# A change to a kernel

A Trainium2 kernel in Tile. Each change is traced through the code before it is run; then its result is given, and at the end why.

## The inputs

From the reference program:

~~~python
kernel_name = 'mk_gnn_preln_d2_gnn_r32_2545f6'
~~~

The reference program's inputs, by name, type and shape:

~~~text
x: float32 [3125, 64]
src: int32 [103125]
dst: int32 [103125]
edge_weight: float32 [103125]
node_vec: float32 [3125]
L0_gnn_w11: float32 [64, 64]
L0_gnn_b11: float32 [64]
L0_gnn_w12: float32 [64, 64]
L0_gnn_b12: float32 [64]
L0_gnn_w21: float32 [64, 128]
L0_gnn_b21: float32 [128]
L0_gnn_w22: float32 [128, 64]
L0_gnn_b22: float32 [64]
L0_gnn_w31: float32 [64, 64]
L0_gnn_b31: float32 [64]
L0_gnn_w32: float32 [64, 64]
L0_gnn_b32: float32 [64]
L1_gnn_init_w: float32 [64, 128]
L1_gnn_init_b: float32 [128]
L1_gnn_te_w1: float32 [128, 128]
L1_gnn_te_b1: float32 [128]
L1_gnn_te_w2: float32 [128, 128]
L1_gnn_te_b2: float32 [128]
L1_gnn_gat_w0: float32 [128, 256]
L1_gnn_att_src0: float32 [8, 32]
L1_gnn_att_dst0: float32 [8, 32]
L1_gnn_gat_b0: float32 [256]
L1_gnn_adj_w0: float32 [128, 256]
L1_gnn_adj_b0: float32 [256]
L1_gnn_bn_g0: float32 [256]
L1_gnn_bn_b0: float32 [256]
L1_gnn_gat_w1: float32 [256, 256]
L1_gnn_att_src1: float32 [8, 32]
L1_gnn_att_dst1: float32 [8, 32]
L1_gnn_gat_b1: float32 [256]
L1_gnn_adj_w1: float32 [256, 256]
L1_gnn_adj_b1: float32 [256]
L1_gnn_bn_g1: float32 [256]
L1_gnn_bn_b1: float32 [256]
L1_gnn_gat_w2: float32 [256, 128]
L1_gnn_att_src2: float32 [8, 16]
L1_gnn_att_dst2: float32 [8, 16]
L1_gnn_gat_b2: float32 [128]
L1_gnn_adj_w2: float32 [256, 128]
L1_gnn_adj_b2: float32 [128]
L1_gnn_bn_g2: float32 [128]
L1_gnn_bn_b2: float32 [128]
L1_gnn_out_w: float32 [128, 64]
L1_gnn_out_b: float32 [64]
~~~

## The kernel

This version passes the check below. Parts that the changes do not touch are left out, as marked.

~~~python
from contextlib import ExitStack
import math
import numpy as np
import concourse.bass as bass
import concourse.tile as tile
from concourse import mybir
from concourse._compat import with_exitstack
F32 = mybir.dt.float32
BF16 = mybir.dt.bfloat16
I32 = mybir.dt.int32
AF = mybir.ActivationFunctionType
ALU = mybir.AluOpType
AX = mybir.AxisListType
PSUM = bass.MemoryType.PSUM
ENG = mybir.EngineType
P = 128
N = 3125
E = 103125
NT = 25
Q = 125
NP = NT * P
D0 = 64
H = 8
LD = 128
GC = 4
GE = GC * P
J = 806
NG = (E + NT * (GE - 1)) // GE
NSLOT = NG * GE
BLK = 512
LN_EPS = 1e-5
BN_EPS = 1e-5
SLOPE = 0.2
GAP = 60.0
NEG = -1e30
CAPS = (64, 44, 42, 40, 39, 38, 37, 36, 36, 35, 34, 34, 33, 33, 32, 31, 31, 30, 30, 29, 28, 27, 26, 25, 23)
CMAX = max(CAPS)
NC = sum(CAPS)
BINS = CMAX + 1
MORE = (44, 24, 22, 21, 20, 19, 18, 17, 17, 16, 16, 15, 15, 14, 14, 13, 13, 13, 12, 11, 11, 10, 10, 8, 7)
RMAX = 48
SHIFT = 10
SG = 8
IN_BLOCKS = "a count of block starts, between 1 and 25, less 1"
def blocks():
    return [(c, min(BLK, NP - c)) for c in range(0, NP, BLK)]
class Base:
    def __init__(self, ctx, tc, ins, out):
        self.tc, self.nc, self.ins, self.out = tc, tc.nc, ins, out
        self.consts = ctx.enter_context(tc.tile_pool(name="consts", bufs=1))
        self.constants()
    def constants(self):
        nc, c = self.nc, self.consts
        self.diff = c.tile([P, P], I32, name="diff")
        nc.gpsimd.iota(self.diff, pattern=[[1, P]], base=0, channel_multiplier=-1)
        self.ident = c.tile([P, P], F32, name="ident")
        nc.vector.tensor_scalar(self.ident, self.diff, 0.0, None, op0=ALU.is_equal)
        self.after = c.tile([P, P], F32, name="after")
        nc.vector.tensor_scalar(self.after, self.diff, 0.0, None, op0=ALU.is_gt)
        self.ones = c.tile([P, P], F32, name="ones")
        nc.vector.memset(self.ones, 1.0)
        self.iota = c.tile([P, P], F32, name="iota")
        nc.gpsimd.iota(self.iota, pattern=[[1, P]], base=0, channel_multiplier=0, allow_small_or_imprecise_dtypes=True)
        self.x = c.tile([P, NT, D0], F32, name="x")
    def weight(self, pool, name, k=1):
        ap = self.ins[name]
        p = ap.shape[0] // k
        t = pool.tile([p, k, ap.shape[1]], F32, name=name)
        self.nc.sync.dma_start(t, ap.rearrange("(k p) f -> p k f", k=k))
        return t
    def column(self, pool, name, k=1):
        ap = self.ins[name]
        t = pool.tile([ap.shape[0] // k, k], F32, name=name)
        with self.nc.allow_non_contiguous_dma(reason="a vector, once"):
            self.nc.scalar.dma_start(t, ap.rearrange("(k p) -> p k", k=k))
        return t
    def row(self, pool, name):
        ap = self.ins[name]
        if len(ap.shape) == 2:
            ap = ap.rearrange("a b -> (a b)")
        t = pool.tile([P, ap.shape[0]], F32, name=name)
        self.nc.scalar.dma_start(t, ap.partition_broadcast(P))
        return t
    def load_x(self):
        nc, x = self.nc, self.ins["x"]
        full = N // P * P
        nc.vector.memset(self.x[:, NT - 1], 0.0)
        nc.scalar.dma_start(self.x[:, : NT - 1], x[:full].rearrange("(t p) d -> p t d", p=P))
        nc.scalar.dma_start(self.x[: N - full, NT - 1], x[full:])
    def norm_relu(self, pool):
        nc = self.nc
        wide = [P, NT, D0]
        m = pool.tile([P, NT], F32, name="ln_m")
        v = pool.tile([P, NT], F32, name="ln_v")
        sq = pool.tile(wide, F32, name="ln_sq")
        nc.vector.reduce_sum(m, self.x, axis=AX.X)
# ... lines 97 to 99 left out
        nc.vector.reduce_sum(v, sq, axis=AX.X)
# ... lines 101 to 105 left out
    def store_rows(self, table, rows, t0, t1):
        self.nc.sync.dma_start(table[t0 * P : t1 * P].rearrange("(t p) d -> p t d", p=P), rows[:, t0:t1])
    def mlp(self, io, acc, weights, F, last, t0, out):
# ... lines 109 to 112 left out
        p1 = ps.tile([F, BLK], F32, name="p1", tag="mm")
        nc.tensor.matmul(p1[:, :w], w1, acc, start=True, stop=True)
        h1 = io.tile([F, BLK], F32, name="gin_h1", bufs=2)
        nc.scalar.activation(h1[:, :w], p1[:, :w], AF.Relu, bias=b1)
        p2 = ps.tile([P, BLK // P, D0], F32, name="p2", tag="mm")
# ... lines 118 to 125 left out
    def embed(self, pool, io, xt):
# ... lines 127 to 129 left out
        b20 = pool.tile([P, 1], F32, name="b20")
        nc.vector.tensor_add(b20, b2, b0)
        wave = pool.tile([P, 2], F32, name="wave")
# ... lines 133 to 137 left out
        for c0, w in blocks():
            n = min(w, N - c0)
            t = io.tile([P, BLK], F32, name="em_t")
# ... lines 141 to 144 left out
            k = io.tile([P, BLK], F32, name="em_k")[:, :w]
# ... lines 146 to 151 left out
            p1 = ps.tile([P, BLK], F32, name="p1", tag="mm")
            nc.tensor.matmul(p1[:, :w], w1, k, start=True, stop=True)
            s = io.tile([P, BLK], F32, name="em_s")[:, :w]
            nc.scalar.activation(s, p1[:, :w], AF.Sigmoid, bias=b1)
            nc.vector.scalar_tensor_tensor(s, p1[:, :w], b1, s, op0=ALU.add, op1=ALU.mult)
            p2 = ps.tile([P, BLK], F32, name="p2", tag="mm")
            nc.tensor.matmul(p2[:, :w], w2, s, start=True, stop=True)
            nc.scalar.activation(xt[:, c0 : c0 + w], p2[:, :w], AF.Identity, bias=b20)
    def add_features(self, pool, io, xt):
        nc, ps = self.nc, self.ps
        w0 = self.weight(pool, "L1_gnn_init_w")[:, 0]
        for c0, w in blocks():
            ht = io.tile([D0, BLK], F32, name="ht")
            for i in range(w // P):
                pt = ps.tile([D0, P], F32, name="pt", tag="tr")
                nc.tensor.transpose(pt, self.h[:, c0 // P + i], self.ident)
                nc.scalar.copy(ht[:, i * P : (i + 1) * P], pt)
            p = ps.tile([P, BLK], F32, name="p1", tag="mm")
            nc.tensor.matmul(p[:, :w], w0, ht[:, :w], start=True, stop=True)
            nc.vector.tensor_add(xt[:, c0 : c0 + w], xt[:, c0 : c0 + w], p[:, :w])
    def lrelu(self, out, z):
        self.nc.vector.scalar_tensor_tensor(out, z, SLOPE, z, op0=ALU.mult, op1=ALU.max)
    def project(self, pool, io, layer, K, D, xt, xw, als, ald):
        nc, ps = self.nc, self.ps
        C = D // H
# ... lines 177 to 179 left out
        S = 5
        for t0 in range(0, NT, S):
            for t in range(t0, t0 + S):
                p = ps.tile([P, D], F32, name="pw", tag="mm")
# ... lines 184 to 186 left out
            for a, o in ((a_s, als), (a_d, ald)):
                m = io.tile([P, S, D], F32, name="am", bufs=2)
# ... lines 189 to 195 left out
    def close(self, pool, io, layer, K, D, xt, yt, parts, spare):
        nc, ps = self.nc, self.ps
        KO = D // P
# ... lines 199 to 201 left out
        bias = pool.tile([P, KO], F32, name="bias")
        nc.vector.tensor_add(bias, gb, ab)
        for c0, w in blocks():
            t0, n = c0 // P, w // P
            given = parts(t0, n)
            for ko in range(KO):
                f = slice(ko * P, (ko + 1) * P)
                p = ps.tile([P, BLK], F32, name="p1", tag="mm")
# ... lines 210 to 218 left out
        for ko in range(KO):
            y = yt[ko]
            st = pool.tile([P, 4], F32, name="st", bufs=2)
# ... lines 222 to 230 left out
            for c0, w in blocks():
                v = y[:, c0 : c0 + w]
                s = io.tile([P, BLK], F32, name="bn_s", bufs=2)[:, :w]
# ... lines 234 to 237 left out
    def finish(self, pool, io, xt):
# ... lines 239 to 241 left out
        for t0 in range(0, NT, 4):
            n = min(4, NT - t0)
            p = ps.tile([P, 4, D0], F32, name="p2", tag="mm")
# ... lines 245 to 253 left out
class General(Base):
    def __init__(self, base, ctx):
        self.__dict__.update(base.__dict__)
        c = ctx.enter_context(self.tc.tile_pool(name="general", bufs=1))
        self.ps = ctx.enter_context(self.tc.tile_pool(name="ps", bufs=2, space=PSUM))
        self.src = c.tile([P, NG * GC], I32, name="src")
        self.rec = c.tile([P, NG * GC, 4], F32, name="rec")
        self.bins = c.tile([1, NG], I32, name="bins")
        self.table = self.tc.dram_tile([NP, D0], F32, name="table")
    def order_edges(self):
        nc, tc, ps = self.nc, self.tc, self.ps
        rec_d = tc.dram_tile([NSLOT + P, 4], F32, name="rec_d")
        with tc.tile_pool(name="order", bufs=1) as sp:
# ... lines 267 to 271 left out
            def load(name, dt, fill):
                t, ap = sp.tile([P, J], dt, name=f"in_{name}"), self.ins[name]
                nc.vector.memset(t, fill)
                for a, b in ((0, 112), (112, 127)):
                    nc.sync.dma_start(t[a:b], ap[a * J : b * J].rearrange("(p j) -> p j", j=J))
                nc.sync.dma_start(t[127:128, : E - 127 * J], ap[127 * J :].rearrange("(p j) -> p j", p=1))
                return t
# ... lines 279 to 281 left out
            ti = sp.tile([P, J], I32, name="ti")
            tf = sp.tile([P, J], F32, name="tf")
            nc.vector.tensor_scalar(ti, dst, 7, None, op0=ALU.arith_shift_right)
            nc.vector.tensor_copy(tf, ti)
            oh = sp.tile([P, NT, J], BF16, name="oh")
            for b in range(NT):
                nc.vector.tensor_scalar(oh[:, b], tf, float(b), None, op0=ALU.is_equal)
            run = sp.tile([P, 1 + NT * J], F32, name="run")
# ... lines 290 to 294 left out
            r = sp.tile([P, J, 4], F32, name="r")
# ... lines 296 to 301 left out
            cnt = sp.tile([P, NT], F32, name="cnt")
            nc.vector.tensor_sub(cnt, run[:, J : 1 + NT * J : J], before)
            pp = ps.tile([P, 2, NT], F32, name="pp", tag="mm")
            nc.tensor.matmul(pp[:, 0], self.after, cnt, start=True, stop=True)
            nc.tensor.matmul(pp[:, 1], self.ones, cnt, start=True, stop=True)
            room_i = sp.tile([P, NT], I32, name="room_i")
            nc.vector.tensor_scalar(room_i, pp[:, 1], float(GE - 1), None, op0=ALU.add)
            nc.vector.tensor_scalar(room_i, room_i, 9, 9, op0=ALU.arith_shift_right, op1=ALU.logical_shift_left)
            room = sp.tile([P, NT], F32, name="room")
            nc.vector.tensor_copy(room, room_i)
            first = sp.tile([P, NT], F32, name="first")
# ... lines 313 to 315 left out
            base = sp.tile([P, NT], F32, name="base")
# ... lines 317 to 319 left out
            start = sp.tile([1, NG], F32, name="start")
            nc.gpsimd.iota(start, pattern=[[GE, NG]], base=0, channel_multiplier=0, allow_small_or_imprecise_dtypes=True)
            ge = sp.tile([1, NG, NT], BF16, name="ge")
# ... lines 323 to 325 left out
            nb = sp.tile([1, NG], F32, name="nb")
# ... lines 327 to 354 left out
    def gather(self, out, table, column, idx=None):
        idx = self.src if idx is None else idx
        self.nc.gpsimd.indirect_dma_start(
            out=out, out_offset=None, in_=table,
            in_offset=bass.IndirectOffsetOnAxis(ap=idx[:, column : column + 1], axis=0),
        )
    def block_of(self, g, *engines):
        return self.nc.values_load(
            self.bins[0:1, g : g + 1], engines=engines, min_val=0, max_val=NT - 1,
            skip_runtime_bounds_check_because=IN_BLOCKS,
        )
    def gin(self, pool, io, layer, last):
# ... lines 367 to 369 left out
        F = w1.shape[1]
        acc = pool.tile([D0, NT, P], F32, name="gin_acc", bufs=2)
        for t in range(NT):
            pt = ps.tile([D0, P], F32, name="pt", tag="tr")
            nc.tensor.transpose(pt, self.h[:, t], self.ident)
            nc.scalar.copy(acc[:, t], pt)
        for g in range(NG):
            rows = io.tile([P, GC, D0], F32, name="gin_rows", bufs=6)
            to = io.tile([P, GC, P], F32, name="gin_to", bufs=3)
            pa = ps.tile([D0, P], F32, name="pa", tag="agg")
# ... lines 380 to 394 left out
    def exact_max(self, pool, io, als_d, als, top):
        nc, tc, ps = self.nc, self.tc, self.ps
        nc.vector.tensor_copy(top, als)
        with tc.For_i(0, NG, 1) as g:
            idx = io.tile([P, GC], I32, name="gm_idx")
            loc = io.tile([P, GC], F32, name="gm_loc")
# ... lines 401 to 404 left out
            val = io.tile([P, GC, H], F32, name="gm_val")
            at = top[:, bass.ds(self.block_of_dynamic(g), 1), :]
            for c in range(GC):
                self.gather(val[:, c], als_d, c, idx)
                to = io.tile([P, P], F32, name="gm_to")
                nc.vector.tensor_scalar(to, self.iota, loc[:, c : c + 1], None, op0=ALU.is_equal)
                off = io.tile([P, P], F32, name="gm_off")
                nc.vector.tensor_scalar(off, to, -NEG, NEG, op0=ALU.mult, op1=ALU.add)
                best = io.tile([P, H], F32, name="gm_best")
                for h0 in range(0, H, 4):
                    pm = ps.tile([P, 4, P], F32, name="pm", tag="tr")
                    for i in range(4):
                        v = io.tile([P, P], F32, name="gm_v")
# ... lines 418 to 423 left out
    def block_of_dynamic(self, g):
        return self.nc.values_load(
            self.bins[0:1, bass.ds(g, 1)], engines=[ENG.DVE], min_val=0, max_val=NT - 1,
            skip_runtime_bounds_check_because=IN_BLOCKS,
        )
    def gat(self, pool, io, layer, K, D, xt, yt):
        nc, tc, ps = self.nc, self.tc, self.ps
        C, W, S = D // H, D + H, 5
        acc = pool.tile([P, NT, W], F32, name="acc")
        als = acc[:, :, D:W]
        bdm = pool.tile([P, NT, 2 * H], F32, name="bdm")
# ... lines 435 to 439 left out
        m8 = pool.tile([P, H], F32, name="m8")
        nc.vector.reduce_max(m8, als.rearrange("p t h -> p h t"), axis=AX.X)
        pt = ps.tile([P, P], F32, name="pt", tag="tr")
        nc.tensor.transpose(pt[:H], m8, self.ident)
        m1 = pool.tile([H, 1], F32, name="m1")
        nc.vector.reduce_max(m1, pt[:H], axis=AX.X)
        pt = ps.tile([P, H], F32, name="pt", tag="tr")
        nc.tensor.transpose(pt, m1.to_broadcast([H, P]), self.ident[:H, :H])
        nc.vector.tensor_copy(m8, pt)
        own = pool.tile([P, NT, H], F32, name="own")
        z = pool.tile([P, NT, H], F32, name="z")
# ... lines 451 to 455 left out
        far = pool.tile([P, 1], F32, name="far")
        nc.vector.reduce_max(far, z, axis=AX.XY)
        pt = ps.tile([1, P], F32, name="pt", tag="tr")
        nc.tensor.transpose(pt, far, self.ident)
        nc.vector.reduce_max(far[:1], pt, axis=AX.X)
        flag = pool.tile([1, 1], I32, name="flag")
# ... lines 462 to 475 left out
        for g in range(NG):
            rows = io.tile([P, GC, W], F32, name="rows", bufs=4)
            for c in range(GC):
                self.gather(rows[:, c], tab, g * GC + c)
            to = io.tile([P, GC, P], F32, name="to", bufs=3)
# ... lines 481 to 484 left out
            pt = ps.tile([P, GC, P], F32, name="pto", tag="tr")
            for c in range(GC):
                nc.tensor.transpose(pt[:, c], to[:, c], self.ident)
            tt = io.tile([P, GC, P], F32, name="tt", bufs=2)
            nc.scalar.copy(tt, pt)
            pl = ps.tile([P, GC, 2 * H], F32, name="pl", tag="lg")
# ... lines 491 to 493 left out
            l = io.tile([P, GC, H], F32, name="l", bufs=2)
# ... lines 495 to 498 left out
            msg = io.tile([P, GC, W], F32, name="msg", bufs=2)
            nc.scalar.activation(msg[:, :, D:], l, AF.Exp)
            pa = ps.tile([P, W], F32, name="pa", tag="agg")
# ... lines 502 to 510 left out
        def parts(t0, n):
            a = acc[:, t0 : t0 + n, :D].rearrange("p t (h c) -> p t h c", c=C)
            nc.vector.tensor_tensor(a, a, own[:, t0 : t0 + n, :, None].to_broadcast([P, n, H, C]), op=ALU.mult)
            return [acc[:, t0 : t0 + n, :D]]
        self.close(pool, io, layer, K, D, xt, yt, parts, acc)
class Fast(Base):
    def __init__(self, base, ctx):
        self.__dict__.update(base.__dict__)
        self.keep = ctx.enter_context(self.tc.tile_pool(name="keep", bufs=1))
        self.node = self.keep.tile([P, NT, 4], I32, name="node")
        self.place = self.keep.tile([P, NT], I32, name="place")
        self.flag = self.keep.tile([1, 1], I32, name="flag")
        self.bad = self.keep.tile([P, 8], F32, name="bad")
        self.edges = self.tc.dram_tile([P * J + P, 2], F32, name="edges")
        self.adj = self.tc.dram_tile([NP * NP + NC * P, 1], F32, name="adj")
        self.hot = self.tc.dram_tile([NT, Q, NP], BF16, name="hot")
        self.adj_rows = self.adj[: NP * NP].rearrange("(s d) f -> s (d f)", d=NP)
    def search(self):
        nc, tc = self.nc, self.tc
        with tc.tile_pool(name="search", bufs=1) as sp, tc.tile_pool(name="search_ps", bufs=1, space=PSUM) as ps:
            def load(name, dt, fill):
                t, ap = sp.tile([P, J], dt, name=f"in_{name}"), self.ins[name]
                nc.vector.memset(t, fill)
                for a, b in ((0, 112), (112, 127)):
                    nc.sync.dma_start(t[a:b], ap[a * J : b * J].rearrange("(p j) -> p j", j=J))
                nc.sync.dma_start(t[127:128, : E - 127 * J], ap[127 * J :].rearrange("(p j) -> p j", p=1))
                return t
            zero = sp.tile([P, NP], F32, name="zero")
            nc.gpsimd.memset(zero, 0.0)
            dst = load("dst", I32, 1 << 20)
            d = sp.tile([P, J], F32, name="d")
# ... lines 542 to 545 left out
            both = sp.tile([P, J + 1, 2], F32, name="both")
# ... lines 547 to 554 left out
            step = sp.tile([P, J], F32, name="step")
            nc.vector.tensor_sub(step[:, 1:], d[:, : J - 1], d[:, 1:])
            nc.vector.reduce_max(bad[:, 0:1], step[:, 1:], axis=AX.X)
            ends = sp.tile([P, 2, P], F32, name="ends")
            for i, j in enumerate((0, J - 1)):
                pt = ps.tile([P, P], F32, name="pt", bufs=2)
# ... lines 561 to 563 left out
            over = sp.tile([P, P - 1], F32, name="over")
            nc.vector.tensor_sub(over, lasts[:, : P - 1], firsts[:, 1:])
            nc.vector.reduce_max(bad[:, 1:2], over, axis=AX.X)
            n = sp.tile([P, NT], F32, name="n")
            nc.gpsimd.iota(n, pattern=[[P, NT]], base=0, channel_multiplier=1, allow_small_or_imprecise_dtypes=True)
            under = sp.tile([P, NT, P], F32, name="under")
# ... lines 570 to 572 left out
            row = sp.tile([P, NT], F32, name="row")
            nc.vector.reduce_sum(row, under, axis=AX.X)
            nc.vector.tensor_scalar(row, row, -1.0, 0.0, op0=ALU.add, op1=ALU.max)
            rowi = sp.tile([P, NT], I32, name="rowi")
            nc.vector.tensor_copy(rowi, row)
            start = sp.tile([P, NT + 1], F32, name="start")
            nc.vector.memset(start[:, NT:], float(E))
            cnt = sp.tile([P, NT], F32, name="cnt")
            for t in range(NT):
                r = sp.tile([P, J], F32, name="r", bufs=6)
# ... lines 583 to 589 left out
            shift = sp.tile([P, 2, P], F32, name="shift")
            nc.vector.tensor_scalar(shift[:, 0], self.diff, -1.0, None, op0=ALU.is_equal)
            nc.vector.tensor_scalar(shift[:, 1], self.diff, float(P - 1), None, op0=ALU.is_equal)
            nx = ps.tile([P, NT], F32, name="nx")
            nc.tensor.matmul(nx, shift[:, 0], start[:, :NT], start=True, stop=False)
            nc.tensor.matmul(nx, shift[:, 1], start[:, 1:], start=False, stop=True)
            deg = sp.tile([P, NT], F32, name="deg")
# ... lines 597 to 605 left out
    def rank(self, sp, ps, count, caps, bad):
        nc = self.nc
        bins = sp.tile([P, BINS], F32, name="bins")
        nc.gpsimd.iota(bins, pattern=[[-1, BINS]], base=CMAX, channel_multiplier=0, allow_small_or_imprecise_dtypes=True)
        oh = sp.tile([P, BINS, NT], F32, name="oh")
# ... lines 611 to 614 left out
        ahead = sp.tile([P, BINS * NT], F32, name="ahead")
        tot = sp.tile([P, BINS * NT], F32, name="tot")
        for c0 in range(0, BINS * NT, BLK):
            w = min(BLK, BINS * NT - c0)
            for lhs, o in ((self.after, ahead), (self.ones, tot)):
                pp = ps.tile([P, BLK], F32, name="pp", tag="pp", bufs=2)
                nc.tensor.matmul(pp[:, :w], lhs, flat[:, c0 : c0 + w], start=True, stop=True)
                nc.scalar.copy(o[:, c0 : c0 + w], pp[:, :w])
        run = sp.tile([P, BINS * NT], F32, name="run")
# ... lines 624 to 626 left out
        most = sp.tile([P, BINS], F32, name="most")
# ... lines 628 to 632 left out
        nc.vector.reduce_max(bad, most, axis=AX.X)
# ... lines 634 to 636 left out
        pl = sp.tile([P, NT], F32, name="pl")
        nc.vector.reduce_sum(pl, run.rearrange("p (d t) -> p t d", t=NT), axis=AX.X)
        nc.vector.tensor_copy(self.place, pl)
    def slots(self):
        nc, tc = self.nc, self.tc
        keep = self.keep
        self.perm = keep.tile([P, NT], I32, name="perm")
        self.idx = keep.tile([P, NT, RMAX], I32, name="idx")
        self.lane = keep.tile([P, NT, NT], F32, name="lane")
        self.void = keep.tile([P, NT, NT + 1], F32, name="void")
        self.none = keep.tile([1, 256 + H], F32, name="none")
        self.celli = keep.tile([P, NC], I32, name="celli")
        self.val = keep.tile([P, NC], F32, name="val")
        self.identb = keep.tile([P, P], BF16, name="identb")
# ... lines 651 to 656 left out
        with tc.tile_pool(name="slots", bufs=1) as sp, tc.tile_pool(name="slots_ps", bufs=1, space=PSUM) as ps:
            under = [sp.tile([P, NT, CMAX], F32, name=f"under{i}") for i in range(2)]
            self.scatter(by_place, [(self.node[:, t], self.place[:, t : t + 1]) for t in range(NT)])
            node = sp.tile([P, NT, 4], I32, name="node_at")
            nc.sync.dma_start(node, by_place.rearrange("(t p) f -> p t f", p=P))
            nodei = sp.tile([P, NT], I32, name="nodei")
            nc.vector.tensor_copy(nodei, node[:, :, 0])
            at = sp.tile([P, NT], I32, name="at")
            nc.vector.tensor_scalar(at, node[:, :, 1], 2.0, None, op0=ALU.mult)
            deg = sp.tile([P, NT], F32, name="deg_at")
            nc.vector.tensor_copy(deg, node[:, :, 2])
            k = sp.tile([P, CMAX], F32, name="k")
            nc.gpsimd.iota(k, pattern=[[1, CMAX]], base=0, channel_multiplier=0, allow_small_or_imprecise_dtypes=True)
            sw = sp.tile([P, NC, 2], F32, name="sw")
            taken = sp.tile([P, NC], F32, name="taken")
# ... lines 672 to 678 left out
            src = sp.tile([P, NC], F32, name="src")
            nc.vector.scalar_tensor_tensor(src, sw[:, :, 0], -float(NP), taken, op0=ALU.add, op1=ALU.mult)
            wgt = sp.tile([P, NC], F32, name="wgt")
            nc.vector.tensor_tensor(wgt, sw[:, :, 1], taken, op=ALU.mult)
            nodef = sp.tile([P, NT], F32, name="nodef")
            nc.vector.tensor_copy(nodef, node[:, :, 0])
            spare = sp.tile([P, NC], F32, name="spare")
# ... lines 686 to 688 left out
            cell = sp.tile([P, NC], F32, name="cell")
# ... lines 690 to 696 left out
            src_p = ps.tile([P, NC], F32, name="src_p")
            nc.scalar.copy(src_p, src)
            wgt_p = ps.tile([P, NC + CMAX], F32, name="wgt_p")
            nc.scalar.copy(wgt_p[:, :NC], wgt)
            order = sp.tile([P, CMAX], F32, name="order")
# ... lines 702 to 704 left out
            def weigh(t):
                n, c = CAPS[t], spans[t]
                wide = [P, n, n]
                same, part = (
                    sp.tile([P, CMAX * CMAX], F32, name=m, bufs=b)[:, : n * n].rearrange("p (i j) -> p i j", j=n)
                    for m, b in (("same", 2), ("part", 1))
                )
                nc.vector.tensor_tensor(
                    same, src[:, c, None].to_broadcast(wide), src_p[:, None, c].to_broadcast(wide), op=ALU.is_equal
                )
                nc.vector.tensor_tensor(part, same, order_p[:, None, :n].to_broadcast(wide), op=ALU.mult)
                again = sp.tile([P, CMAX], F32, name="again", bufs=2)[:, :n]
                nc.vector.reduce_max(again, part, axis=AX.X)
                nc.vector.tensor_tensor(again, again, order_p[:, :n], op=ALU.is_equal)
                nc.vector.tensor_tensor(again, again, taken[:, c], op=ALU.mult)
                nc.vector.tensor_tensor(again, again, cell[:, c], op=ALU.mult)
                nc.vector.tensor_tensor(celli[:, c], again, spare[:, c], op=ALU.add)
                nc.vector.tensor_tensor(same, same, wgt_p[:, None, c].to_broadcast(wide), op=ALU.mult)
                nc.vector.reduce_sum(val[:, c], same, axis=AX.X)
            def put(t):
                for q in range(spans[t].start, spans[t].stop):
                    self.scatter(self.adj, [(val[:, q : q + 1], celli[:, q : q + 1])], "adj")
# ... lines 727 to 729 left out
            key = sp.tile([P, NC], F32, name="key")
            slot = sp.tile([P, NC], F32, name="slot")
            nc.gpsimd.iota(slot, pattern=[[1, NC]], base=0, channel_multiplier=0, allow_small_or_imprecise_dtypes=True)
            ends = sp.tile([P, NT], F32, name="ends")
# ... lines 734 to 738 left out
            key_p = ps.tile([P, NC], F32, name="key_p")
            nc.scalar.copy(key_p, key)
            NF = (NT + 7) // 8 * 8
            tops = sp.tile([P, NT, NF], F32, name="tops")
            nc.vector.memset(tops, -1.0)
            more = sp.tile([P, NT], F32, name="more")
            row = sp.tile([P, NT, RMAX + 1], F32, name="row")
            nc.vector.memset(row, 0.0)
            nc.vector.tensor_copy(row[:, :, RMAX], nodef)
            for t, c in enumerate(spans):
                n = CAPS[t]
                wide = [P, NT, n]
# ... lines 751 to 754 left out
                nc.vector.tensor_tensor(u, u, key_p[:, None, c].to_broadcast(wide), op=ALU.mult)
                nc.vector.reduce_max(tops[:, t, :NT], u, axis=AX.X)
            for t, c in enumerate(spans):
                for i in range(0, NF, 8):
                    nc.vector.match_replace(key[:, c], tops[:, t, i : i + 8], key[:, c], 0.0)
                left = sp.tile([P, CMAX], F32, name="left", bufs=2)[:, : CAPS[t]]
# ... lines 761 to 767 left out
            worst = sp.tile([P, 2], F32, name="worst")
            nc.vector.reduce_max(worst[:, 0:1], self.bad[:, :5], axis=AX.X)
            pt = ps.tile([1, P], F32, name="pt1", tag="pp", bufs=2)
            nc.tensor.transpose(pt, worst[:, 0:1], self.ident)
            nc.vector.reduce_max(worst[:1, 1:2], pt, axis=AX.X)
            nc.vector.tensor_scalar(self.flag, worst[:1, 1:2], 0.0, None, op0=ALU.is_le)
            for t in range(3, NT):
# ... lines 775 to 783 left out
            lanes = sp.tile([P, NT, NF], F32, name="lanes")[:Q]
            nc.sync.dma_start(lanes, tops_d[:N].rearrange("(t p) f -> p t f", p=Q))
            rows = sp.tile([P, NT, RMAX + 1], F32, name="rows_at")
            nc.sync.dma_start(rows, rows_d.rearrange("(t p) f -> p t f", p=P))
            int_ = sp.tile([P, NT, RMAX], I32, name="int")
            block = sp.tile([P, NT], F32, name="block")
            nc.gpsimd.iota(block, pattern=[[Q, NT]], base=1, channel_multiplier=0, allow_small_or_imprecise_dtypes=True)
            lane, void = self.lane[:Q], self.void[:Q]
            nc.vector.tensor_copy(int_[:Q, :, :NT], lanes[:, :, :NT])
# ... lines 793 to 800 left out
            src = sp.tile([P, NT, RMAX], F32, name="src_at")
            nc.vector.tensor_copy(src, int_)
            off = sp.tile([P, NT, RMAX], F32, name="off")
            nc.vector.tensor_scalar(off, src, 0.0, float(N + 1), op0=ALU.is_equal, op1=ALU.mult)
            nc.vector.scalar_tensor_tensor(self.idx, src, -1.0, off, op0=ALU.add, op1=ALU.add)
    def hots(self, pool, ps):
        nc = self.nc
        by_srcs = [pool.tile([P, NT, P], BF16, name=f"by_src{i}")[:Q] for i in range(2)]
        for a in by_srcs:
            nc.gpsimd.memset(a[:, :, Q:], 0.0)
        iota = ps.tile([P, P], F32, name="iota_p", bufs=1)
        nc.scalar.copy(iota, self.iota)
        for t in range(NT):
            oh = pool.tile([P, NT, P], BF16, name="oh", bufs=2)[:Q, :, :Q]
# ... lines 815 to 820 left out
            for s0 in range(0, NT, 8):
                n = min(8, NT - s0)
                pt = ps.tile([P, 8, P], BF16, name="pt", tag="mm")
                for i in range(n):
                    nc.tensor.transpose(pt[:Q, i, :Q], oh[:, s0 + i], self.identb[:Q, :Q])
                nc.scalar.copy(by_src[:, s0 : s0 + n, :Q], pt[:Q, :n, :Q])
            nc.sync.dma_start(self.hot[t], by_src.rearrange("p s d -> p (s d)"))
    def scatter(self, table, rows, group="place"):
        for row, idx in rows:
            st = self.nc.gpsimd.indirect_dma_start(
                out=table, out_offset=bass.IndirectOffsetOnAxis(ap=idx, axis=0), in_=row, in_offset=None
            )
            if group:
                self.tc.declare_no_dep(st.ins, group=group, reason="each has a row of its own")
                self.tc.add_to_no_dep_group(group, st.ins)
    def fetch(self, out, table, idx):
        self.nc.gpsimd.indirect_dma_start(
            out=out, out_offset=None, in_=table, in_offset=bass.IndirectOffsetOnAxis(ap=idx, axis=0)
        )
    def gin(self, pool, io, layer, last, h, out):
        nc, ps, L = self.nc, self.ps, f"L0_gnn_%s{layer}%d"
        ap = self.ins[L % ("w", 1)]
        F = ap.shape[1]
        w1 = pool.tile([2 * D0, F], F32, name=f"gin_w{layer}")
# ... lines 845 to 848 left out
        for t0, t1 in ((0, 8), (8, 16), (16, NT)):
            n = (t1 - t0) * P
            pa = ps.tile([2 * D0, 3, BLK], F32, name="pa", tag="gin").rearrange("p b c -> p (b c)")
            cols = [(c, min(BLK, n - c)) for c in range(0, n, BLK)]
            for s0 in range(0, NT, 2):
                two = range(s0, min(s0 + 2, NT))
                tiles = []
                for s in two:
                    a = io.tile([P, 9 * P], F32, name="adj_t", bufs=8)
                    nc.sync.dma_start(a[:, :n], self.adj_rows[s * P : (s + 1) * P, t0 * P : t1 * P])
                    tiles.append(a)
                for c, w in cols:
                    for i, s in enumerate(two):
                        nc.tensor.matmul(
                            pa[i * D0 : (i + 1) * D0, c : c + w], h[:, s], tiles[i][:, c : c + w], start=s0 == 0,
                            stop=s0 + i >= NT - 2 and i == 1,
                        )
            for t in range(t0, t1):
                c = (t - t0) * P
                nc.tensor.matmul(
                    pa[:D0, c : c + P], h[:, t], self.ident, start=False, stop=(c + P) % BLK == 0 or t == t1 - 1
                )
            for c, w in cols:
                acc = io.tile([2 * D0, BLK], F32, name="gin_acc", bufs=2)
                nc.scalar.copy(acc[:, :w], pa[:, c : c + w])
                self.mlp(io, acc[:, :w], (w1, w2, b1, b2), F, last, t0 + c // P, out)
    def gat(self, layer, K, D, xt, yt):
        nc, tc = self.nc, self.tc
        C, W, KO = D // H, D + H, D // P
# ... lines 878 to 883 left out
        with ExitStack() as ctx:
            pool = ctx.enter_context(tc.tile_pool(name=f"gat{layer}", bufs=1))
            split = [pool.tile([P, NT, W], BF16, name=f"split{i}")[:Q] for i in range(3)]
            ald = pool.tile([P, NT, H], F32, name="ald")[:Q]
            stat = pool.tile([P, NT, 2 * H], F32, name="stat")[:Q]
            back = pool.tile([P, NT, 2 * H], F32, name="back")[:Q]
            gb, ab, bg, bb = (self.column(pool, name(n), KO) for n in ("gat_b", "adj_b", "bn_g", "bn_b"))
            bias = pool.tile([P, KO], F32, name="bias")
# ... lines 892 to 894 left out
            with tc.tile_pool(name=f"gat_a{layer}", bufs=2) as ap, tc.tile_pool(
                name=f"gat_ps_a{layer}", bufs=3, space=PSUM
            ) as ps:
                gw = ap.tile([P, K, W + H], F32, name="gw", bufs=1)
# ... lines 899 to 901 left out
                for i, n in enumerate(("att_src", "att_dst")):
                    a = self.row(ap, name(n))
                    m = ap.tile([P, K, D], F32, name="am")
# ... lines 905 to 908 left out
                S = 5
                for t0 in range(0, NT, S):
                    row = ap.tile([P, S, W], F32, name="row")[:Q]
                    for t in range(t0, t0 + S):
                        p = ps.tile([P, BLK], F32, name="pw", tag="mm")[:Q, : W + H]
# ... lines 914 to 920 left out
                    left = ap.tile([P, S, W], F32, name="left", bufs=1)[:Q]
# ... lines 922 to 925 left out
                for c0, w in blocks():
                    for ko in range(KO):
                        p = ps.tile([P, BLK], F32, name="p1", tag="mm")
# ... lines 929 to 933 left out
                        d = ap.tile([P, BLK], F32, name="dense")
                        nc.scalar.activation(d[:, :w], p[:, :w], AF.Identity, bias=bias[:, ko : ko + 1])
                        nc.sync.dma_start(dense[ko, :, c0 : c0 + w], d[:, :w])
            with tc.tile_pool(name=f"gat_sum{layer}", bufs=2) as io, tc.tile_pool(
# ... lines 938 to 940 left out
            with tc.tile_pool(name=f"gat_io{layer}", bufs=2) as io, tc.tile_pool(
# ... lines 942 to 944 left out
    def add_edges(self, io, ps, layer, D, xt, yt, split, ald, stat, tab, ald_d, res, more):
        nc = self.nc
        C, W = D // H, D + H
        HALF = NT // 2
        NS = NT + 1
        two = xt[0].bitcast(BF16)
        hot = [two[:, :NP], two[:, NP:], io.tile([P, NP], BF16, name="hot", bufs=1)]
        tiles = [a[:Q, : HALF * W].rearrange("p (s w) -> p s w", w=W) for a in (xt[1], yt[0], yt[1])]
        def load(t):
            nc.sync.dma_start(hot[t % 3][:Q], self.hot[t])
        def gather(t, s0, n, rows):
            for i in range(0, n, 2):
                g = ps.tile([P, 2, BLK], F32, name="g", tag="g", bufs=2)
                for j in range(2):
                    s = s0 + i + j
                    one = hot[t % 3][:Q, s * P : s * P + Q] if s < NT else self.identb[:Q, :Q]
                    for k, a in enumerate(split):
                        nc.tensor.matmul(g[:Q, j, :W], one, a[:, t if s == NT else s], start=k == 0, stop=k == 2)
                nc.scalar.copy(rows[:, i : i + 2], g[:Q, :, :W])
        def parts(t):
            last = io.tile([P, 2, W], F32, name="last")[:Q]
            return [(0, HALF, tiles[2 * t % 3]), (HALF, HALF, tiles[(2 * t + 1) % 3]), (2 * HALF, 2, last)]
        def logits(name, n, rows=P):
            a = ps.tile([P, BLK], F32, name=name, tag=name)[:rows]
            half = BLK // 2
            e = a[:, BLK - n * H :] if n * H > half else a[:, half : half + n * H]
            l = io.tile([P, n * H], F32, name=f"l{name}", bufs=1)[:rows] if n * H > half else a[:, : n * H]
            return (v.rearrange("p (k h) -> p k h", h=H) for v in (l, e))
        def bend(l, n):
            z = io.tile([P, RMAX, H], F32, name="z")[: l.shape[0], :n]
            nc.vector.tensor_scalar(z, l, SLOPE, None, op0=ALU.mult)
            nc.vector.tensor_tensor(l, l, z, op=ALU.max)
        def weigh(t, now):
            l, e = logits("le1", NS, Q)
            wide = [Q, NS, H]
            for s0, n, rows in now:
                nc.vector.tensor_tensor(
                    l[:, s0 : s0 + n], rows[:, :, D:], ald[:, t, None, :].to_broadcast([Q, n, H]), op=ALU.add
                )
            nc.vector.tensor_tensor(l, l, self.void[:Q, t, :, None].to_broadcast(wide), op=ALU.add)
            bend(l, NS)
            self.exps(l, e, stat[:, t])
            return e
        def times(rows, e, s0, n):
            r = rows[:, :n, :D].rearrange("p k (h c) -> p k h c", c=C)
            nc.vector.tensor_tensor(r, r, e[:, s0 : s0 + n, :, None].to_broadcast([*r.shape[:3], C]), op=ALU.mult)
        def add_part(pa, e, s0, n, rows):
            times(rows, e, s0, n)
            m = n // 2 if s0 == 0 else n
            if m < n:
                nc.vector.tensor_add(rows[:, :m, :D], rows[:, :m, :D], rows[:, m:n, :D])
            for j in range(m):
                nc.tensor.matmul(
                    pa, self.ident[:Q, :Q], rows[:, j, :D], start=s0 + j == 0, stop=s0 + n == NS and j == m - 1
                )
        late = []
        def others(t):
            at = io.tile([P, H], F32, name="at", bufs=3)
            self.fetch(at, ald_d, self.perm[:, t : t + 1])
            groups = []
            for k0 in range(0, MORE[t], SG):
                rows = io.tile([P, SG, W], F32, name="rows", bufs=MORE[0] // SG + 1)
                n = min(SG, MORE[t] - k0)
                for k in range(n):
                    self.fetch(rows[:, k], tab, self.idx[:, t, k0 + k : k0 + k + 1])
                groups.append((rows, k0, n))
            if len(late) > 1:
                self.scatter(*late.pop(0))
            return at, groups
        def add_others(t, at, groups):
            l, e = logits("le2", MORE[t])
            for rows, k0, n in groups:
                nc.vector.tensor_tensor(
                    l[:, k0 : k0 + n], rows[:, :n, D:], at[:, None, :].to_broadcast([P, n, H]), op=ALU.add
                )
            bend(l, MORE[t])
            o = io.tile([P, D + 2 * H], F32, name="o2", bufs=4)
            self.exps(l, e, o[:, D:])
            pa = ps.tile([P, D], F32, name="pa2", tag="pa2")
            for rows, k0, n in groups:
                times(rows, e, k0, n)
                for k in range(n):
                    nc.tensor.matmul(pa, self.ident, rows[:, k, :D], start=k0 + k == 0, stop=k0 + k == MORE[t] - 1)
            nc.scalar.copy(o[:, :D], pa)
            late.append((more, [(o, self.perm[:, t : t + 1])], None))
        due = [sum(MORE[: t + 1]) + 2 * (t + 1) for t in range(NT)]
        done = 0
        load(0)
        load(1)
# ... lines 1034 to 1037 left out
        for t in range(NT):
            ahead = t + 1 < NT
            if t + 2 < NT:
                load(t + 2)
            nxt = parts(t + 1) if ahead else []
            pa = ps.tile([P, D], F32, name="pa1", tag="pa1")[:Q]
            for i in range(3):
                if ahead:
                    gather(t + 1, *nxt[i])
                add_part(pa, e, *now[i])
            o = io.tile([P, D], F32, name="o1")[:Q]
            nc.scalar.copy(o, pa)
            nc.scalar.dma_start(res[t * Q : (t + 1) * Q], o)
            while done < NT and due[done] <= t * due[-1] / NT:
                add_others(done, *others(done))
                done += 1
            if ahead:
                now, e = nxt, weigh(t + 1, nxt)
        while done < NT:
            add_others(done, *others(done))
            done += 1
        for a in late:
            self.scatter(*a)
    def exps(self, l, e, stat):
        nc = self.nc
        den, top = stat[:, :H], stat[:, H:]
        nc.vector.reduce_max(top, l.rearrange("p k h -> p h k"), axis=AX.X)
        nc.vector.tensor_tensor(l, l, top[:, None, :].to_broadcast(l.shape), op=ALU.subtract)
        nc.scalar.activation(e, l, AF.Exp)
        nc.vector.reduce_sum(den, e.rearrange("p k h -> p h k"), axis=AX.X)
    def close_rows(self, pool, io, ps, D, yt, stat, back, dense, res, more, bg, bb, spare):
        nc = self.nc
        C, KO = D // H, D // P
# ... lines 1071 to 1073 left out
        m = pool.tile([P, NT, H], F32, name="m")[:Q]
# ... lines 1075 to 1084 left out
        sums = pool.tile([P, KO, 8], F32, name="sums")
        for b, t0 in enumerate(range(0, NT, 4)):
# ... lines 1087 to 1089 left out
            for name, part, s in (("got1", res, top1), ("got2", more, top2)):
                a = io.tile([P, 4, D], F32, name=name)[:Q]
                nc.sync.dma_start(a[:, :n], part[:, t0 : t0 + n, :D])
                v = a[:, :n].rearrange("p t (h c) -> p t h c", c=C)
                nc.vector.tensor_tensor(v, v, s[:, t0 : t0 + n, :, None].to_broadcast([Q, n, H, C]), op=ALU.mult)
                given.append(a)
            for ko in range(KO):
                f = slice(ko * P, (ko + 1) * P)
                d = io.tile([P, BLK], F32, name="dense", bufs=4)
                nc.sync.dma_start(d[:, :w], dense[ko, :, c0 : c0 + w])
                p = ps.tile([P, BLK], F32, name="p1", tag="mm")
                for i in range(n):
                    for j, a in enumerate(given):
                        nc.tensor.matmul(
                            p[:, i * Q : (i + 1) * Q], a[:, i, f], self.ident[:Q, :Q], start=j == 0, stop=j == 1
                        )
                nc.vector.tensor_tensor(d[:, :w], d[:, :w], p[:, :w], op=ALU.add)
                nc.scalar.activation(yt[ko][:, c0 : c0 + w], d[:, :w], AF.Identity, accum_out=sums[:, ko, b : b + 1])
        for ko in range(KO):
            y = yt[ko]
            st = pool.tile([P, 4], F32, name="st", bufs=2)
            sq = spare[:, :N]
            nc.vector.reduce_sum(st[:, 0:1], sums[:, ko, : b + 1], axis=AX.X)
            nc.vector.tensor_scalar(st[:, 0:1], st[:, 0:1], 1.0 / N, None, op0=ALU.mult)
            nc.vector.tensor_scalar(y[:, :N], y[:, :N], st[:, 0:1], None, op0=ALU.subtract)
# ... lines 1115 to 1119 left out
            for c0, w in blocks():
                w = min(w, N - c0)
                v = y[:, c0 : c0 + w]
                s = io.tile([P, BLK], F32, name="bn_s", bufs=2)[:, :w]
# ... lines 1124 to 1127 left out
GATS = ((1, 256), (2, 256), (2, 128))
def features(tc, ctx, k):
    pool = ctx.enter_context(tc.tile_pool(name="xts", bufs=1))
    k.h = pool.tile([P, NT, D0], F32, name="h")
    return [[pool.tile([P, NP], F32, name=f"xt{i}{j}") for j in range(2)] for i in range(2)]
def gats(tc, k, xts):
    tc.nc.vector.memset(xts[0][0][:, N:], 0.0)
    cur, nxt = xts
    for layer, (K, D) in enumerate(GATS):
        with tc.tile_pool(name=f"gat{layer}", bufs=1) as gp, tc.tile_pool(name=f"gat_io{layer}", bufs=2) as io:
            k.gat(gp, io, layer, K, D, cur, nxt)
        cur, nxt = nxt, cur
    with tc.tile_pool(name="end", bufs=1) as gp:
        k.finish(gp, gp, cur[0])
@with_exitstack
def general(ctx: ExitStack, tc: tile.TileContext, base):
# ... lines 1144 to 1146 left out
    with tc.tile_pool(name="gin", bufs=1) as gp, tc.tile_pool(name="gin_io", bufs=2) as io:
# ... lines 1148 to 1156 left out
def fast(ctx: ExitStack, tc: tile.TileContext, k):
    pool = ctx.enter_context(tc.tile_pool(name="xts", bufs=1))
    cur, nxt = ([pool.tile([P, NP], F32, name=f"xt{i}{j}") for j in range(2)] for i in range(2))
    with tc.tile_pool(name="fgin", bufs=1) as gp, tc.tile_pool(name="fgin_io", bufs=2) as io:
        h = [gp.tile([P, NT, D0], F32, name=f"h{i}") for i in range(2)]
        with tc.tile_pool(name="hots_ps", bufs=3, space=PSUM) as k.ps:
# ... lines 1163 to 1165 left out
            with tc.tile_pool(name="hots", bufs=1) as hp:
                k.hots(hp, k.ps)
        tc.no_sync_barrier()
        with tc.tile_pool(name="fgin_ps", bufs=2, space=PSUM) as k.ps:
# ... lines 1170 to 1174 left out
        with tc.tile_pool(name="fadd_ps", bufs=2, space=PSUM) as k.ps:
            k.add_features(gp, gp, cur[0])
    tc.nc.vector.memset(cur[0][:, N:], 0.0)
    for layer, (K, D) in enumerate(GATS):
        k.gat(layer, K, D, cur, nxt)
        cur, nxt = nxt, cur
    with tc.tile_pool(name="end", bufs=1) as gp, tc.tile_pool(name="end_ps", bufs=2, space=PSUM) as k.ps:
# ... lines 1182 to 1196 left out
def kernel(**inputs):
# ... lines 1198 to 1207 left out
    ins = {
        n[3:]: nc.dram_tensor(n, a.shape, mybir.dt.from_np(a.dtype), kind="ExternalInput").ap() for n, a in arrays.items()
    }
    out = nc.dram_tensor("out_0", [N, D0], F32, kind="ExternalOutput").ap()
# ... lines 1212 to 1216 left out
~~~

## The check

Each version is built for the chip and then run in the instruction-level simulator with its race detector on. The run must end, and the outputs must be finite and agree with the reference within bounds. A version can fail by a data race, a semaphore race, a deadlock, NaN or inf, wrong values, a read of memory that it has not written, or a refusal by the build. The simulator fills memory that was never written with NaN and refuses most reads of bytes that still belong to an earlier tile. Tile gives a tile its slot at its first write; tiles of one tag take their slots in the order in which the code first writes them, while other ready work may be reordered; a deadlock over slots is found when the kernel is built.

## Change 1, to the kernel above

~~~diff
--- before.py
+++ after.py
@@ -807,7 +807,7 @@
         nc = self.nc
         by_srcs = [pool.tile([P, NT, P], BF16, name=f"by_src{i}")[:Q] for i in range(2)]
         for a in by_srcs:
-            nc.gpsimd.memset(a[:, :, Q:], 0.0)
+            nc.vector.memset(a[:, :, Q:], 0.0)
         iota = ps.tile([P, P], F32, name="iota_p", bufs=1)
         nc.scalar.copy(iota, self.iota)
         for t in range(NT):
@@ -990,12 +990,15 @@
             nc.vector.tensor_tensor(r, r, e[:, s0 : s0 + n, :, None].to_broadcast([*r.shape[:3], C]), op=ALU.mult)
         def add_part(pa, e, s0, n, rows):
             times(rows, e, s0, n)
-            m = n // 2 if s0 == 0 else n
-            if m < n:
-                nc.vector.tensor_add(rows[:, :m, :D], rows[:, :m, :D], rows[:, m:n, :D])
-            for j in range(m):
+            m = (n, n // 2, 0)[s0 // HALF]
+            add = [rows[:, j, :D] for j in range(m, n)]
+            if m:
+                acc = io.tile([P, D], F32, name="acc")[:Q]
+                nc.vector.reduce_sum(acc, rows[:, :m, :D].rearrange("p k d -> p d k"), axis=AX.X)
+                add.append(acc)
+            for j, a in enumerate(add):
                 nc.tensor.matmul(
-                    pa, self.ident[:Q, :Q], rows[:, j, :D], start=s0 + j == 0, stop=s0 + n == NS and j == m - 1
+                    pa, self.ident[:Q, :Q], a, start=s0 + j == 0, stop=s0 + n == NS and j == len(add) - 1
                 )
         late = []
         def others(t):
@@ -1011,7 +1014,7 @@
             if len(late) > 1:
                 self.scatter(*late.pop(0))
             return at, groups
-        def add_others(t, at, groups):
+        def weigh_others(t, at, groups):
             l, e = logits("le2", MORE[t])
             for rows, k0, n in groups:
                 nc.vector.tensor_tensor(
@@ -1020,11 +1023,15 @@
             bend(l, MORE[t])
             o = io.tile([P, D + 2 * H], F32, name="o2", bufs=4)
             self.exps(l, e, o[:, D:])
+            return t, groups, e, o
+        def add_others(t, groups, e, o):
             pa = ps.tile([P, D], F32, name="pa2", tag="pa2")
             for rows, k0, n in groups:
                 times(rows, e, k0, n)
                 for k in range(n):
                     nc.tensor.matmul(pa, self.ident, rows[:, k, :D], start=k0 + k == 0, stop=k0 + k == MORE[t] - 1)
+            return t, o, pa
+        def end_others(t, o, pa):
             nc.scalar.copy(o[:, :D], pa)
             late.append((more, [(o, self.perm[:, t : t + 1])], None))
         due = [sum(MORE[: t + 1]) + 2 * (t + 1) for t in range(NT)]
@@ -1044,17 +1051,24 @@
             for i in range(3):
                 if ahead:
                     gather(t + 1, *nxt[i])
+                if i == 2:
+                    weighed = None
+                    while done < NT and due[done] <= t * due[-1] / NT:
+                        if weighed:
+                            end_others(*add_others(*weighed))
+                        weighed = weigh_others(done, *others(done))
+                        done += 1
                 add_part(pa, e, *now[i])
             o = io.tile([P, D], F32, name="o1")[:Q]
             nc.scalar.copy(o, pa)
             nc.scalar.dma_start(res[t * Q : (t + 1) * Q], o)
-            while done < NT and due[done] <= t * due[-1] / NT:
-                add_others(done, *others(done))
-                done += 1
+            added = weighed and add_others(*weighed)
             if ahead:
                 now, e = nxt, weigh(t + 1, nxt)
+            if added:
+                end_others(*added)
         while done < NT:
-            add_others(done, *others(done))
+            end_others(*add_others(*weigh_others(done, *others(done))))
             done += 1
         for a in late:
             self.scatter(*a)
~~~

### Trace

1. The diff, hunk by hunk.
- `hots`: the zero fill of `a[:, :, Q:]` ([125, 25, 3] BF16, SBUF) moves from GpSimd to VectorE.
- `add_part`: the in-place halving goes. `reduce_sum` writes a new `io` tile `acc` ([P, D] F32, own tag), and the operands and flags of the `pa1` matmuls change.
- `add_others` is split into `weigh_others` (tag `le2`, tile `o2`), `add_others` (tag `pa2`, tiles `rows`) and `end_others` (the copy into `o`, then the append to `late`).
- Main loop: the due work moves before the third `add_part`. The last block's matmuls come after the `o1` store, and its copy after `weigh(t + 1, nxt)`.
- Tail loop: the three parts are called in sequence.

2. `nc.vector.memset(a[:, :, Q:], 0.0)`. The destination is SBUF, which VectorE writes. The start is byte 250 in each block of 128, a multiple of the 2-byte element. The three columns 125 to 127 are filled for all 25 blocks, and `nc.scalar.copy(by_src[:, s0 : s0 + n, :Q], ...)` fills the other 125. The DMA to `self.hot[t]` therefore still reads only written bytes. The tile dependency orders fill before DMA whichever engine fills. Closed.

3. Does the index into `(n, n // 2, 0)[s0 // HALF]` stay right? `HALF = NT // 2` is 12. `parts` gives (0, 12), (12, 12), (24, 2), so the quotients are 0, 1, 2 and m is 12, 6, 0.
- s0=0: `add` starts empty and receives `acc`, the sum of rows 0 to 11. One matmul, `start` true since 0+0==0, `stop` false since 12 is not `NS` = 26.
- s0=12: `add` is rows 6 to 11 and then `acc` of rows 0 to 5. Seven matmuls, no start, no stop.
- s0=24: m=0, so no `acc`; rows 0 and 1 go in, and stop falls on j=1 with 24+2==26.
All 26 slots are summed once. The start matmul covers all of [125, D], so later matmuls accumulate on set bits; the Trainium skill's PSUM page asks that the first matmul of a group clear the bits, and this one does.

4. Is the reduction legal and shaped right? `rows[:, :m, :D].rearrange("p k d -> p d k")` has shape [125, D, m], steps 1 and W, and partitions in dim 0. Axis X drops m and leaves [125, D], which is `acc`. Input and output are F32 in SBUF. `times` wrote rows 0 to n-1 in columns :D just before, in full. The matmul operand `acc` is [125, D] against `self.ident[:Q, :Q]`; D is 256 or 128, within 512 columns. VectorE to VectorE and VectorE to TensorE orders come from tile tracking. Closed for both D.

5. Could the `acc` slots block? Assuming `io` is the `gat_io` pool with `bufs=2`, two `acc` tiles per t are first written in order, each read by one matmul in the same call. A third waits only for the matmul of i=0. That matmul waits for `pa1`, which the previous `nc.scalar.copy(o, pa)` freed. No later-traced instruction is needed.

6. Space: `acc` adds at most 2 x 1024 = 2048 bytes. The visible large residents for D=256 are roughly `xts` 51.2 K, `keep` about 19 K, `consts` about 9 K, `gat` about 44 K, and `io` about 72 K (`rows` 6 x 8448 = 50688, `hot` 6400, the rest under 16 K). That is about 195 thousand bytes against about 212,800. The margin is well over 5 KiB. PSUM receives no new tag.

7. Can the due loop keep two `le2` or `pa2` tiles alive? `g` takes 2 x 2 banks and `le1`, `le2`, `pa1`, `pa2` one each, which fills eight, so each of the last four has one slot.
With two blocks d and d+1 due in one t:
- first trip: `weighed` is None, so `weigh_others(d)` writes `le2`;
- second trip: `end_others(*add_others(*weighed))` reads `e` of d, fills and drains `pa2`, and only then do `others(d+1)` and `weigh_others(d+1)` run;
- after the third `add_part`: `add_others(d+1)` reads its `e` and fills `pa2`; `end_others` drains it after `weigh`.
The next `le2` write comes at a later t or in the tail loop, after those reads. `weigh(t + 1, nxt)` uses only `le1`, so the late drain of `pa2` holds nothing it needs. Closed.

8. `rows` slots: `MORE[0] // SG + 1` is 6, and block 0 has 44 entries, 6 groups. Block 1 needs 3 slots freed. Its `others` call follows `add_others(0)` in both paths, so the releasing matmuls are traced before the new fetches. Those matmuls need `pa2`, whose preceding drain is also traced earlier. No cycle.

9. `o2` and `late`: `others` pops one entry when two are held, before `weigh_others` makes its `o`. `end_others` of the previous block always comes before the next `others`. At most two held plus one current stay under 4 buffers. `o[:, D:]` is filled by `exps` and `o[:, :D]` by the copy before the append, so the scatter reads a full tile.

10. Does `e` of `le1` survive the insertion? The `e` inside `weigh_others` is local, so the outer one is unchanged for `add_part(pa, e, *now[2])`. `le1` is rewritten only in `weigh(t + 1, nxt)`, after that read. The new blocks between gather and add touch neither `now[2]` nor `nxt`. `last` has two buffers for t and t+1, as both need.

11. The three shared tiles: at t, `gather(t + 1, *nxt[1])` overwrites `tiles[2 * t % 3]`, which is `now[0]`. The readers are `reduce_sum` of i=0 and the matmul of `acc`, traced before; the tile's own history orders the overwrite after the reduce. No view escapes tracking.

12. First and last trips: t=0 has `due[0]` = 46 > 0, so `weighed` is None, `added` is None and the copy is skipped. At t=24 `ahead` is false, yet i reaches 2, so `weighed` is set, and `added` is ended after the skipped `weigh`. The tail loop ends each block before the next, and `late` is then flushed. `weighed` and `added` are tuples or None, so their truth tests do not touch an operand.

13. Left out in part: `add_edges` start lines, `gat` pool lines and `hots` lines; the verdict does not rest on them. The riskiest new access is the deferred read of `le2` and drain of `pa2` with one slot each; the line `end_others(*add_others(*weighed))` ahead of the next `weigh_others` closes it. The new sum differs only in F32 rounding order. No fault was found; the forecast is a pass.

Verdict before the run: it passes the check (chance of passing: 90 in 100).

### Result

The version passed the check. It also gave the right result on a Trainium2 chip.

## Why change 1 passed

A near version deadlocked:

~~~text
DeadlockException: Deadlock detected!
Tile rows_11537 (needed by I-11540, InstDMACopy from kernel.py::837) is waiting for a slot of tag 'rows' (without tag= or offset=, a tile's tag is its name) of pool 'gat_sum0' (bufs=6); all of that tag's slots are held by rows_11018, rows_11043, rows_11083, rows_11108, rows_11318, rows_11343.
Tile le2_11127 (needed by I-11128, InstTensorTensor from kernel.py::1020) is waiting for a slot of tag 'le2' (without tag= or offset=, a tile's tag is its name) of pool 'gat_ps_sum0' (bufs=1); all of that tag's slots are held by le2_11068.
If the tiles on a line above must be live at the same time, raise bufs= for their tag or give some of them another tag.
[cut]
~~~

From that version to this one:

~~~diff
--- before.py
+++ after.py
@@ -1053,7 +1053,9 @@
                     gather(t + 1, *nxt[i])
                 if i == 2:
-                    weighed = []
+                    weighed = None
                     while done < NT and due[done] <= t * due[-1] / NT:
-                        weighed.append(weigh_others(done, *others(done)))
+                        if weighed:
+                            end_others(*add_others(*weighed))
+                        weighed = weigh_others(done, *others(done))
                         done += 1
                 add_part(pa, e, *now[i])
@@ -1061,9 +1063,9 @@
             nc.scalar.copy(o, pa)
             nc.scalar.dma_start(res[t * Q : (t + 1) * Q], o)
-            added = [add_others(*a) for a in weighed]
+            added = weighed and add_others(*weighed)
             if ahead:
                 now, e = nxt, weigh(t + 1, nxt)
-            for a in added:
-                end_others(*a)
+            if added:
+                end_others(*added)
         while done < NT:
             end_others(*add_others(*weigh_others(done, *others(done))))
~~~

The riskiest place is a `t` in which two blocks of `others` fall due. `le2` has one slot, and the `e` from `weigh_others` is last read by `times` in `add_others`. `due[-1]` is 400 + 50 = 450. At t=17 the threshold is 306, so `due[12]` = 290 and `due[13]` = 306 both qualify. t=22 and t=24 also have two each.

The line `end_others(*add_others(*weighed))` traces the first block's last reads of `le2`, and its drain of `pa2`, before the second block's `weigh_others`.

The near version had `weighed.append(weigh_others(done, *others(done)))` and ran `add_others` only after the loop. The second block's first write of `le2` then stood ahead of the reads that free the slot. The message says this directly: `le2_11127` waits in a `bufs=1` tag held by `le2_11068`. Likely these are the two blocks of t=17. The `rows` line likely follows from it: groups already fetched keep all six slots because their `add_others` matmuls are stuck, so `rows_11537` waits too.

The rule comes from the check's slot description and the message, under the written order that `tc.manual_schedule()` fixes for each engine around `add_edges`: tiles of one tag are first written in code order, and a write that needs a slot waits until an old tile is released, so with that order fixed and one slot for the tag, the old tile's last read should be traced ahead of the new tile's first write.

The trace in hindsight. The forecast was right. Step 7 decided it, tracing two due blocks through the single `le2` and `pa2` slots; step 8 did the same for `rows`.

Step 5 is false in "Assuming `io` is the `gat_io` pool": the message names `gat_sum0` as the pool of `rows`, which is an `io` tile. Its `acc` argument is unaffected, since that pool is also opened with `bufs=2`. Step 11 wrongly lists the matmul of `acc` among the readers of the shared tile: for i=0 that matmul reads only `acc`, and the tile's last reader is `reduce_sum`; the order it concludes still holds.

Step 7 took one slot for `le2` from a bank count. The message confirms it with `bufs=1`. Step 6 rested partly on left-out allocations; the pass settles that the space suffices. Steps 3 and 4 recount correctly: 1, 7 and 2 matmuls. The passing run and the chip's right result leave their operand and accumulation doubts closed for this version.

To carry over. When a Tile helper under the written order that `tc.manual_schedule()` fixes is split so that its readers run later, find the iterations where the loop runs it more than once, and check that each one-slot tile's last read is traced before the next tile of that tag is first written.
